# A change to a kernel

A Trainium2 kernel in raw Bass. Each change is traced through the code before it is run; then its result is given, and at the end why.

## The inputs

From the reference program:

~~~python
kernel_name = 'mk_macaron_d1_jaxref_r4_0318c1'
_drawn_inputs = setup_inputs
def setup_inputs(seed: int=0):
    np.random.seed(seed)
    _w = jnp.asarray
    def _L0_attn_setup():
        import jax, jax.numpy as jnp
        import numpy as np
        NUM_HEADS = 16
        ROPE_BASE = 10000.0
        QK_GAIN_INIT = 12.0
        EPS = 1e-06
        ROPE_MASK = jnp.asarray(np.tile([1.0, 0.0], NUM_HEADS // 2), dtype=jnp.float32)
        def _rope_cos_sin(seqlen, head_dim, dtype):
            half = head_dim // 2
            inv_freq = ROPE_BASE ** (-jnp.arange(0, half, dtype=jnp.float32) / half)
            theta = jnp.arange(seqlen, dtype=jnp.float32)[:, None] * inv_freq[None, :]
            return (jnp.cos(theta).astype(dtype), jnp.sin(theta).astype(dtype))
        def _apply_rope(t, cos, sin):
            d2 = t.shape[-1] // 2
            t1, t2 = (t[..., :d2], t[..., d2:])
            c = cos[None, :, None, :]
            s = sin[None, :, None, :]
            return jnp.concatenate([t1 * c - t2 * s, t1 * s + t2 * c], axis=-1)
        def _unit_norm(t):
            return t * jax.lax.rsqrt(jnp.sum(t * t, axis=-1, keepdims=True) + EPS)
        key = jax.random.key(seed)
        k0, k1, k2 = jax.random.split(key, 3)
        B, S, Dm = (2, 512, 512)
        x = jax.random.normal(k0, (B, S, Dm), dtype=jnp.float32)
        w_qkv = jax.random.normal(k1, (Dm, 3 * Dm), dtype=jnp.float32) * Dm ** (-0.5)
        w_out = jax.random.normal(k2, (Dm, Dm), dtype=jnp.float32) * Dm ** (-0.5)
        q_gain = jnp.full((NUM_HEADS,), QK_GAIN_INIT, dtype=jnp.float32)
        return {'x': x, 'w_qkv': w_qkv, 'w_out': w_out, 'q_gain': q_gain}
    _L0_attn_in = _L0_attn_setup()
    def _L0_ffn_setup():
        import jax, jax.numpy as jnp
        import numpy as np
        DIM_IN = 512
        DIM_HIDDEN = 2048
        key = jax.random.key(seed)
        k_x, k_g, k_u, k_d = jax.random.split(key, 4)
        s_in = 1.0 / np.sqrt(DIM_IN)
        s_hid = 1.0 / np.sqrt(DIM_HIDDEN)
        x = jax.random.normal(k_x, (4, 512, DIM_IN), dtype=jnp.float32)
        w_gate = jax.random.uniform(k_g, (DIM_HIDDEN, DIM_IN), jnp.float32, -s_in, s_in)
        w_up = jax.random.uniform(k_u, (DIM_HIDDEN, DIM_IN), jnp.float32, -s_in, s_in)
        w_down = jax.random.uniform(k_d, (DIM_IN, DIM_HIDDEN), jnp.float32, -s_hid, s_hid)
        return {'x': x, 'w_gate': w_gate, 'w_up': w_up, 'w_down': w_down}
    _L0_ffn_in = _L0_ffn_setup()
    _d = {'L0_attn_x': _L0_attn_in['x'], 'L0_attn_w_qkv': _L0_attn_in['w_qkv'], 'L0_attn_w_out': _L0_attn_in['w_out'], 'L0_attn_q_gain': _L0_attn_in['q_gain'], 'L0_ffn_w_gate': _L0_ffn_in['w_gate'], 'L0_ffn_w_up': _L0_ffn_in['w_up'], 'L0_ffn_w_down': _L0_ffn_in['w_down']}
    _x0 = _d['L0_attn_x']
    _d['L0_attn_x'] = jax.random.normal(jax.random.fold_in(jax.random.key(seed), 1), (8, 512, 512), dtype=_x0.dtype)
    del _x0
    return _d
def setup_inputs(seed=0):
    import zlib
    import numpy as np
    out = dict(_drawn_inputs(seed))
    spreads = {'L0_attn_q_gain': (12.0, 0.2)}
    factors = {}
    for name, (base, spread) in spreads.items():
        noise = np.random.default_rng([zlib.crc32(name.encode()), seed]).standard_normal(out[name].shape)
        drawn = base * np.exp(spread * noise) if base else spread * noise
        out[name] = jnp.asarray(drawn.astype(out[name].dtype))
    for name, factor in factors.items():
        out[name] = (out[name] * factor).astype(out[name].dtype)
    return out
~~~

## The kernel

This version passes the check below. Parts that the changes do not touch are left out, as marked.

~~~python
import concourse.bass as bass
from concourse import mybir
from concourse.alu_op_type import AluOpType as ALU
ACT = mybir.ActivationFunctionType
AX_X = mybir.AxisListType.X
RMAX = bass.bass_isa.ReduceOp.max
F32, F16, BF16, I32 = mybir.dt.float32, mybir.dt.float16, mybir.dt.bfloat16, mybir.dt.int32
P = 128
B, S, D, H = 8, 512, 512, 16
HD = D // H
HID = 2048
KC = D // P
TT = S // P
HC = HID // P
HH = H // 2
TH = S // 2
GH = 4
ST = 3 * HD
MR = 2 * GH
# ... lines 20 to 23 left out
LEAST = 2.0 ** -60
MASKED = -1e36
EXP_BITS = 0x7F800000
LN2 = 0.6931471805599453
def build(nc, x, w_qkv, w_out, q_gain, w_gate, w_up, w_down, rope, out):
    def sb(name, cols, dt):
        return nc.alloc_sbuf_tensor(name, [P, cols], dt)
    WG = sb("WG", 2 * KC * HID, F16)[:, :].rearrange("p (s k n) -> p s k n", s=2, k=KC)
    WU = sb("WU", 2 * KC * HID, F16)[:, :].rearrange("p (s k n) -> p s k n", s=2, k=KC)
    WD = sb("WD", 2 * HC * D, F16)[:, :].rearrange("p (s k n) -> p s k n", s=2, k=HC)
# ... lines 34 to 36 left out
    for name, words in (("xa", TT * D), ("xt", KC * S), ("ffn", 2 * TH + 2 * TH), ("xn", D), ("qt", HH * S // 2),
# ... lines 38 to 49 left out
    xa = words("xa").rearrange("p (t d) -> p t d", t=TT)
    xb = words("xb").rearrange("p (t d) -> p t d", t=TT)
    X = [xa, xb]
# ... lines 53 to 72 left out
    FAR = HC - 2
# ... lines 74 to 76 left out
    RAW = [arena[:, 2048 * (i + 1):2048 * (i + 2)].rearrange("p (i d) -> p i d", i=4) for i in range(4)]
    wide = WQ.rearrange("p s k n -> p (s k n)").bitcast(F32), WO.rearrange("p s k n -> p (s k n)").bitcast(F32)
    WD32 = [wide[q // 3][:, q % 3 * 4 * D:(q % 3 + 1) * 4 * D].rearrange("p (k n) -> p k n", n=D) for q in range(4)]
    assert at - KC * 3 * D >= place["work"][0] and place["kt"][0] + place["kt"][1] >= place["qt"][0] + D + FAR * TH
    RAWQ = arena[:, at - KC * 3 * D:at].rearrange("p (k n) -> p k n", k=KC)
    WDflat = WD.rearrange("p s k n -> p (s k n)").bitcast(F32)
    RAWD = [WDflat[:, HID * i:HID * (i + 1)] for i in range(4)]
    RAWO = words("xb")
    ident = sb("ident", P, F32)
    ident16 = sb("ident16", P, F16)
    identb = sb("identb", P, BF16)
    maskq = sb("maskq", P, BF16)
    ropet = sb("ropet", TT * 64, F32)
    ropev = ropet[:, :].rearrange("p (t c) -> p t c", t=TT)
    gain = sb("gain", 5 * H, F32)
# ... lines 92 to 98 stand in the diff
    qmax = sb("qmax", KC, F32)
    pick = sb("pick", GH, F32)
    dmax = sb("dmax", HC, F32)
    pgs = sb("pgs", HC, F32)
    gmax = sb("gmax", 3, F32)
    gall = sb("gall", 3, F32)
    gpow = sb("gpow", 3, F32)
    grec = sb("grec", 3, F32)
    gscale = sb("gscale", 3, F32)
    unscale = sb("unscale", 4, F32)
    stat = sb("stat", 6 * TT, F32)
    mv = sb("mv", 2 * TT, F32)
    var2 = sb("var2", TT, F32)
# ... lines 112 to 116 left out
    mneg = sb("mneg", TT * HH, F32)
    mst = sb("mst", TT * MR, F16)
    yrec = sb("yrec", GH * TT, F32)
    lnbias = sb("lnbias", 1, F32)
    psum = nc.alloc_psum_tensor("psum", [P, 8 * 512], F32)
    def ps(b, a=0, n=512):
        return psum[:, b * 512 + a:b * 512 + a + n]
    def ps16(b):
        return psum[:, b * 512:(b + 1) * 512].bitcast(F16)
    def wd_bank(m):
        return (0, 1, 2, 6, 7)[m % 5]
    QSEG = {3: 0, 2: 512, 0: 896, 1: 1024}
    KSEG = {0: 0, 1: 512, 3: 896, 2: 1024}
# ... lines 130 to 136 stand in the diff
        st_hi st_lo qt_ps kt_ps qt_ev kt_ev s1_ps smax_done mst_done mt_ps mt_copied mrow_done
        s2_ps exp_done cut_done phi_done plo_done pv_ps y_read ynorm_done yt_ps yt_hi yt_lo op_ps
        gu_ps tanh_done a_done gated h_hi h_lo down_done dve_chain pool_chain"""
    s = {n: nc.alloc_semaphore(n) for n in names.split()}
    STEPS = 2 * HC
    PARK = nc.dram_tensor("park", (2, TH, D), F32, kind="Internal").ap()
    EARLY, LATER = (2, 0, 1), (B - 3, 1, 0)
    HALVES = [(0, 0, 0), (0, 0, 1), EARLY, (1, 0, 0), (1, 0, 1), (0, 1, 0), (0, 1, 1), (2, 0, 0)]
    for b in range(3, B):
        HALVES += [h for h in ((b - 2, 1, 0), (b - 2, 1, 1), (b, 0, 0), (b, 0, 1)) if h != LATER]
    HALVES += [(B - 2, 1, 0), (B - 2, 1, 1), LATER, (B - 1, 1, 0), (B - 1, 1, 1)]
    steps = [(b, f, HC * th + c) for b, f, th in HALVES for c in range(HC)]
    place_of_step = {step: j for j, step in enumerate(steps)}
# ... lines 150 to 152 left out
        p, th = slot(b, u, t // 2)
        return X[p][:, 2 * th + t % 2, :]
    def xt_of(b, u, t):
        p, th = slot(b, u, t // 2)
        return XT[p][:, :, :, th * TH + t % 2 * P:th * TH + (t % 2 + 1) * P]
    def ffn_units(j):
# ... lines 159 to 162 left out
        units = [gate, up, down] if i % HC == 0 else [down, gate, up]
        if HC < j <= n:
            units[0] = units[0] + [("gated", j - 1)]
            units[1] = units[1] + [("parts", j - 1)]
        if down and i % HC == HC - 1:
# ... lines 168 to 171 left out
    def order():
        o = []
        pieces = []
        for j in range(HC):
            pieces += [[("gate", j)] + [("gated", j - 1)] * (j > 0), [("up", j)] + [("parts", j - 1)] * (j > 0)]
        pieces += [[("down", 0), ("gated", HC - 1)], [("down", 1), ("parts", HC - 1)]] + [[("down", j)] for j in range(2, HC - 2)]
        pieces += [piece for j in range(HC, len(steps) + 2) for piece in ffn_units(j)]
# ... lines 179 to 185 left out
        def put(*stages):
            if goal["count"] is not None:
                return
            for stage in stages:
                seen[stage] = at[0]
                o.append(stage)
                held[0] = stage[0] == "values" or held[0] and stage[0] != "y out"
        def normalize(after, b, u, tiles):
            stage = {}
            for i, t in enumerate(tiles):
                for n, name in zip(PACE, ("stats", "norm", "turn", "split")):
                    stage.setdefault(3 * i + n, []).append((name, b, u, t))
            for n in range(max(stage) + 1):
                side.append((after, sorted(stage.get(n, []), key=lambda x: ("split", "turn", "norm", "stats").index(x[0]))))
        def next_side():
            _, stages = side.pop(0)
            put(*stages)
            turned[:] = [stage for stage in stages if stage[0] == "turn"]
        def beside():
            if side and at[0] >= side[0][0] and not (held[0] and "turn" in [name for name, *_ in side[0][1]]):
                next_side()
        def piece(light=True):
            if at[0] == len(pieces) or goal["count"] is not None:
                return
            for name, j in [stage for stage in pieces[at[0]] if stage[0] == "gate"]:
                b, f, i = steps[j]
                while i % HC == 0 and ("split", b, 2 * f, 2 * (i // HC) + 1) not in seen:
                    next_side()
            put(*pieces[at[0]])
            at[0] += 1
            if later and at[0] >= later[0][0]:
                put(later.pop(0)[1])
            for name, j in [stage for stage in pieces[at[0] - 1] if stage[0] == "residual"]:
                b, f, i = steps[j]
                th = i // HC
                tiles = (2 * th, 2 * th + 1)
                if (b, f, th) == EARLY:
                    put(("store", "x1", b, th))
                    later.append((at[0] + 3, ("load", "x", 1, 1)))
# ... lines 225 to 227 left out
                else:
                    put(("store", "out", b, th))
                    after = {(0, 1): (2, 1, 1), (B - 2, 0): (B - 3, 2, 0)}.get((b, th), (b + 2, 0, th))
                    if after[0] < B and (b, f, th) != LATER:
                        later.append((at[0] + 3, ("load", ("x", "x1", "x2")[after[1]], after[0], after[2])))
# ... lines 233 to 244 left out
        def bank3(*stages):
            while turned and goal["count"] is None:
                piece()
            put(*stages)
# ... lines 249 to 251 left out
        def projections(b, hf, w):
            for t in range(TT + 1):
                if t < TT:
                    until(("split", b, 1, t))
                    put(("qkv", b, hf, t))
                if t:
                    put(("unit", b, hf, t - 1))
                if t < TT:
                    put(("qk out", b, hf, t))
                fill(w["qk"] if t else w["qk first"])
                if t == 0 and hf:
                    bank3(("y turn", b, 0, 1))
                if t < TT:
                    put(("v out", b, hf, t))
                if t == TT:
                    fill(w["ends"])
                if t:
                    put(("stack", b, hf, t - 1))
                    fill(w["stack"])
                    bank3(("stack turn", b, hf, t - 1), ("stack out", b, hf, t - 1))
# ... lines 272 to 274 left out
        def maxima(b, hf, h, w):
            put(("scores max", b, hf, h))
            for bank in range(3):
                fill(w, False)
                put(("row max", b, hf, h, bank))
        def max_group(b, hf, g, w):
            put(("maxima", b, hf, g))
            fill(w["maxima"])
            bank3(("max rows", b, hf, g))
            fill(w["max rows"])
            put(("max rows copy", b, hf, g))
        def heads(b, hf, w):
# ... lines 287 to 289 left out
            for h in range(HH):
                put(("scores", b, hf, h), ("exp", b, hf, h, 0))
                fill(w["scores"])
                put(("exp", b, hf, h, 1))
# ... lines 294 to 296 left out
                put(("exp high", b, hf, h, 0))
                if h:
                    put(("y out", b, hf, h - 1))
                fill(w["high"])
                put(("exp high", b, hf, h, 1))
                if h:
                    put(("y norm", b, hf, h - 1))
                put(("exp low", b, hf, h, 0))
                fill(w["low"], False)
                put(("exp low", b, hf, h, 1))
                if h == GH:
                    bank3(("y turn", b, hf, 0))
# ... lines 309 to 314 left out
            if hf == 0:
                bank3(("values", b, hf, HH - 1))
                fill(w["end values"])
                put(("y out", b, hf, HH - 1), ("y norm", b, hf, HH - 1))
        def out(b, w):
            put(("out part", b, 0))
            bank3(("values", b, 1, HH - 1))
            fill(w["out 0"])
            put(("y out", b, 1, HH - 1), ("y norm", b, 1, HH - 1), ("out part", b, 1))
            fill(w["out 1"])
            bank3(("y turn", b, 1, 1))
            put(("out part", b, 2))
            fill(w["out 2"])
            for t in range(TT - 1):
                put(("out", b, t), ("out residual", b, t))
            fill(w["out 3"])
            if goal["count"] is None:
                normalize(at[0], b, 2, (0, 1) if b != B - 3 else (2, 3))
            put(("out part", b, TT - 1), ("out", b, TT - 1), ("out residual", b, TT - 1))
            if b == B - 3:
                put(("store", "x2", b, 0))
                if goal["count"] is None:
                    later.append((at[0] + 3, ("load", "x", B - 1, 0)))
        def attention(b):
            w = FEW if b in SHORT else MANY
            for hf in range(2):
                projections(b, hf, w)
                heads(b, hf, w)
# ... lines 343 to 359 stand in the diff
        late.update({37 + 2 * k: [("magnitude", 0, k)] for k in range(KC)})
        late.update({45: [("magnitude", 1, 0)], 47: [("scales", 0, 0)], 50: [("weights", 1, 0)]})
        late.update({53 + 2 * g: [("pickers", g)] for g in range(GH)})
        late.update({52 + 4 * k: [("weights", 0, k)] for k in range(KC)})
        while ("split", 0, 1, 1) not in seen or at[0] < first_piece[2, 0, HC] - 12:
            piece()
            put(*late.get(at[0], []))
            if at[0] == first_piece[0, 0, STEPS - 8]:
                normalize(at[0], 2, 0, (2, 3))
                normalize(at[0], 1, 0, (0, 1))
        for b in range(B):
            if b:
                if b - 1 != B - 3:
# ... lines 373 to 375 left out
            end = first_piece[b, 1, 0 if b != B - 3 else HC] - 3 * LEFT
# ... lines 377 to 388 left out
    MANY = {"qk": 1.88, "qk first": 1, "ends": 3, "stack": 2, "v first": 1.25, "turned": 1, "max first": 0.4,
            "maxima": 1, "max rows": 1, "scores": 1, "exp": 1.5, "high": 1, "low": 1, "max": 1,
            "head": 1, "end": 1, "end values": 1, "out 0": 1, "out 1": 2, "out 2": 1, "out 3": 1}
    FEW = {"qk": 1, "qk first": 2, "ends": 2.4, "stack": 2, "v first": 1, "turned": 1, "max first": 0.32,
           "maxima": 1, "max rows": 1, "scores": 0.8, "exp": 1.2, "high": 0.8, "low": 0.8, "max": 0.56,
           "head": 0.56, "end": 1, "end values": 1, "out 0": 1.25, "out 1": 1.25, "out 2": 1, "out 3": 1.5}
    ORDER = order()
    norms = [stage[1:] for stage in ORDER if stage[0] == "norm"]
    place_of_norm = {norm: k for k, norm in enumerate(norms)}
# ... lines 398 to 401 left out
    def head_no(b, hf, h):
        return b * H + hf * HH + h
# ... lines 404 to 412 left out
    def loaded(what):
        th = 0 if what in LOADS[0] else 1
        return f"x_in{th}", 16 * (LOADS[th].index(what) + 1)
    def stored(what):
        th = 0 if what in STORES[0] else 1
        return f"stored{th}", 16 * (STORES[th].index(what) + 1)
    def run(stages):
        for stage in ORDER:
            if stage[0] in stages:
                stages[stage[0]](*stage[1:])
    with nc.Block() as block:
        @block.sync
# ... lines 425 to 440 stand in the diff
            sp.wait_ge(s["w_tr"], 8)
            sp.dma_start(RAWO.rearrange("p (k n) -> p k n", k=KC), w_out.rearrange("(k p) n -> p k n", p=P)).then_inc(s["out_in"], 16)
            sp.wait_ge(s["pro_lo"], 1)
            sp.wait_ge(s["xn_done"], TT)
            sp.dma_start(xb[:, 0:2, :], half_of(x[1], 0)).then_inc(s["x_in0"], 16)
            sp.dma_start(xb[:, 2:4, :], half_of(x[2], 1)).then_inc(s["x_in1"], 16)
            def store(kind, b, th):
                what = kind, b, th
                if kind == "out":
                    name, k = half_done(b, 1, th)
                    sp.wait_ge(s[name], k)
                    (p, at), to = slot(b, 2, th), half_of(out[b], th)
                elif kind == "x1":
                    name, k = half_done(b, 0, th)
                    sp.wait_ge(s[name], k)
                    (p, at), to = slot(b, 0, th), PARK[0].rearrange("(t p) d -> p t d", p=P)
                else:
                    sp.wait_ge(s["x2_done"], TT * b + 2 * th + 2)
                    (p, at), to = (b % 2, th), PARK[1].rearrange("(t p) d -> p t d", p=P)
                sp.dma_start(to, X[p][:, 2 * at:2 * at + 2, :]).then_inc(s[stored(what)[0]], 16)
            def load(kind, b, th):
                what = kind, b, th
                if kind == "x1":
                    name, k = stored(what)
                    sp.wait_ge(s[name], k)
                    gone, at, of = ("out", 0, 1), (b % 2, th), PARK[0].rearrange("(t p) d -> p t d", p=P)
                elif kind == "x2":
                    name, k = stored(what)
                    sp.wait_ge(s[name], k)
                    gone, at, of = ("out", B - 2, 0), slot(b, 2, th), PARK[1].rearrange("(t p) d -> p t d", p=P)
                else:
                    gone = {(1, 1): ("x1", 2, 1), (B - 1, 0): ("x2", B - 3, 0)}.get((b, th), ("out", b - 2, th))
                    at, of = slot(b, 0, th), half_of(x[b], th)
                name, k = stored(gone)
                sp.wait_ge(s[name], k)
                p, half = at
                sp.dma_start(X[p][:, 2 * half:2 * half + 2, :], of).then_inc(s[loaded(what)[0]], 16)
            run({"store": store, "load": load})
            for th in range(2):
                sp.wait_ge(s[f"stored{th}"], 16 * len(STORES[th]))
        @block.gpsimd
        def _(pool):
            n = [0]
            def link(ins):
                n[0] += 1
                ins.then_inc(s["pool_pro"], 1)
                pool.wait_ge(s["pool_pro"], n[0])
            for m in (ident, ident16, identb, maskq):
                link(nc.gpsimd.memset(m[:, :], 0.0))
            link(nc.gpsimd.memset(mhalf[:, :], -0.5))
            rows = pick[ST:ST + MR, :]
            link(nc.gpsimd.memset(rows, 4096.0))
            link(nc.gpsimd.affine_select(out=rows, in_=rows, compare_op=ALU.is_ge, fill=0.0, base=0, pattern=[[-2, GH]], channel_multiplier=1))
            link(nc.gpsimd.affine_select(out=rows, in_=rows, compare_op=ALU.is_ge, fill=0.0, base=1, pattern=[[2, GH]], channel_multiplier=-1))
            link(nc.gpsimd.memset(mst[:, :], 0.0))
            link(nc.gpsimd.memset(halves("v"), 1.0))
            for m in (ident, ident16, identb):
                link(nc.gpsimd.affine_select(out=m[:, :], in_=m[:, :], compare_op=ALU.not_equal, fill=1.0,
                                             base=0, pattern=[[-1, P]], channel_multiplier=1))
            nc.gpsimd.affine_select(out=maskq[:, :], in_=maskq[:, :], compare_op=ALU.is_ge, fill=MASKED,
                                    base=0, pattern=[[-1, P]], channel_multiplier=1).then_inc(s["c_made"], 1)
# ... lines 502 to 504 left out
            def stats(b, u, t):
                pool.wait_ge(s["var_ready"], place_of_norm[b, u, t] + 1)
                nc.gpsimd.tensor_tensor(rstd[:, t:t + 1], var2[:, t:t + 1], mhalf[:, 0:1], ALU.pow).then_inc(s["rstd_ready"], 1)
            def qkv_out(b, hf, t):
                c = slice(16 * (t % 2), 16 * (t % 2) + 16)
                pool.wait_ge(s["ssq_ready"], tile_no(b, hf, t) + 1)
                nc.gpsimd.tensor_tensor(rn[:, c], ss2[:, c], mhalf[:, :], ALU.pow).then_inc(s["r_ready"], 1)
            def rotate(b, hf, t):
# ... lines 513 to 517 left out
                def table(a, w):
                    return ropev[:, t, a:a + w].unsqueeze(1).broadcast_to([P, HH, w])
                nc.gpsimd.tensor_tensor(U, ev, table(0, HD), ALU.mult)
                nc.gpsimd.tensor_tensor(W[:, :, 0:hw], ev[:, :, hw:HD], table(HD, hw), ALU.mult)
                turns[0] += 1
                nc.gpsimd.tensor_tensor(W[:, :, hw:HD], ev[:, :, 0:hw], table(HD + hw, hw), ALU.mult).then_inc(s["pool_chain"], 1)
# ... lines 524 to 530 left out
                pool.wait_ge(s["exp_done"], 2 * k + m + 1)
                if m:
                    zero(P32[:, KSEG[1]:KSEG[1] + P].unsqueeze(1), 1)
                    zero(P32[:, KSEG[3]:KSEG[3] + 2 * P].rearrange("p (a n) -> p a n", a=2), 2).then_inc(s["cut_done"], 1)
                else:
                    zero(P32[:, 0:P].unsqueeze(1), 1).then_inc(s["cut_done"], 1)
            def wd_scales(*_):
                pool.wait_ge(s["gmax_in"], 1)
                nc.gpsimd.partition_all_reduce(gall[:, 0:1], gmax[:, 0:1], P, RMAX).then_inc(s["gmax_all"], 1)
            def scales(*_):
                pool.wait_ge(s["gmax_in"], 3)
                nc.gpsimd.partition_all_reduce(gall[:, 1:3], gmax[:, 1:3], P, RMAX).then_inc(s["gmax_all"], 1)
            run({"stats": stats, "qk out": qkv_out, "unit": rotate, "exp": exp, "wd scales": wd_scales, "scales": scales})
# ... lines 544 to 551 stand in the diff
            def w_out(j):
                act.wait_ge(s["w_tr"], j + 1)
                W = WG if j < 4 else WU
                for k in range(KC):
                    nc.scalar.activation(W[:, 0, k, (j % 4) * 512:(j % 4 + 1) * 512], ps((j % 2) * 4 + k), ACT.Copy).then_inc(s["w_hi"], 1)
            def wait(name, k):
                act.wait_ge(s[name], k)
            def wd_out(m):
                act.wait_ge(s["dn_tr"], m + 1)
                q, t = m // 4, m % 4
                nc.scalar.activation(WD32[q][:, :, t * P:(t + 1) * P], ps(wd_bank(m)).rearrange("p (k n) -> p k n", n=P), ACT.Copy).then_inc(s["dn_st"], 1)
            def wd_parts(k):
                act.wait_ge(s["scales"], 1)
# ... lines 565 to 570 left out
            def split(b, u, t):
                act.wait_ge(s["xt_ps"], place_of_norm[b, u, t] + 1)
                th = t // 2
                if (b, u, th) == (1, 0, 1):
                    act.wait_ge(s["gu_ps"], place_of_step[2, 0, 2 * HC - 1] + 1)
                elif (b, u, th) == (2, 1, 1):
                    act.wait_ge(s["gu_ps"], place_of_step[0, 1, 2 * HC - 1] + 1)
                elif (b, u, th) == (B - 1, 0, 0):
                    act.wait_ge(s["op_ps"], TT * (B - 2))
                elif (b, u, th) == (B - 3, 2, 0):
                    act.wait_ge(s["gu_ps"], place_of_step[B - 2, 1, HC - 1] + 1)
                elif u == 0 and b > 1 and (b, th) != (2, 1):
                    act.wait_ge(s["gu_ps"], place_of_step[b - 2, 1, HC * (th + 1) - 1] + 1)
# ... lines 584 to 613 left out
            def exp(b, hf, h, m):
# ... lines 615 to 618 left out
                nc.scalar.activation(P32[:, c], ps(0, 0, SW)[:, c], ACT.Exp, bias=lnbias[:, 0:1], scale=hscale[:, c1:c1 + 1]).then_inc(s["exp_done"], 1)
# ... lines 620 to 628 left out
            def gated(j):
                c = steps[j][2] % HC
# ... lines 631 to 633 left out
                nc.scalar.activation(fH[j % 2], ps(4 + j % 2, 0, TH), ACT.Tanh, scale=tscale[:, c:c + 1]).then_inc(s["tanh_done"], 1)
            def parts(j):
                act.wait_ge(s["gated"], j + 1)
                if j >= HC:
                    act.wait_ge(s["down_done"], j - 1)
                nc.scalar.activation(H2(j)[0], fH[j % 2], ACT.Copy).then_inc(s["h_hi"], 1)
            def weights(out_, k):
                if out_:
                    act.wait_ge(s["scales"], 2)
# ... lines 643 to 645 left out
                    nc.scalar.activation(WQ[:, 0, k], RAWQ[:, k], ACT.Copy, scale=gscale[:, 1:2]).then_inc(s["pro_hi"], 1)
            run({"pickers": pickers, "w rows": scale_rows, "w out": w_out, "wd out": wd_out, "wd parts": wd_parts, "split": split, "qk out": qk_out, "v out": v_out, "stack": stack, "stack out": stack_out, "max rows": max_rows,
                 "weights": weights, "exp": exp, "exp high": exp_high, "y turn": y_turn, "gated": gated, "parts": parts})
        @block.vector
        def _(dve):
            V_ = nc.vector
            n = [0]
            def link(ins):
                n[0] += 1
                ins.then_inc(s["dve_pro"], 1)
                dve.wait_ge(s["dve_pro"], n[0])
            def power_of_two(out, in_):
# ... lines 658 to 686 stand in the diff
                dve.wait_ge(s[name], k)
            def chained(ins):
                links[0] += 1
                ins.then_inc(s["dve_chain"], 1)
                dve.wait_ge(s["dve_chain"], links[0])
            def stats(b, u, t):
                th = t // 2
                if (b, u, th) in ((2, 1, 1), (B - 3, 2, 0)):
                    wait(*loaded((f"x{u}", b, th)))
                elif u == 2:
                    dve.wait_ge(s["x2_done"], TT * b + t + 1)
                elif u == 1:
                    dve.wait_ge(s["x1_done"], half_done(b, 0, th)[1] - 1 + t % 2)
                else:
                    wait(*loaded(("x", b, th)))
                chained(V_.bn_stats(stat[:, 6 * t:6 * t + 6], x_of(b, u, t)))
                chained(V_.bn_aggr(mv[:, 2 * t:2 * t + 2], stat[:, 6 * t:6 * t + 6]))
                V_.tensor_scalar(var2[:, t:t + 1], mv[:, 2 * t + 1:2 * t + 2], LN_EPS, 2.0 ** -18, ALU.add, ALU.mult).then_inc(s["var_ready"], 1)
            xn_reader = [None, None]
# ... lines 706 to 711 stand in the diff
                V_.tensor_scalar(xn[i], x_of(b, u, t), mv[:, 2 * t:2 * t + 1], rstd[:, t:t + 1], ALU.subtract, ALU.mult).then_inc(s["xn_done"], 1)
            def split(b, u, t):
                dve.wait_ge(s["xt_hi"], place_of_norm[b, u, t] + 1)
                xt = xt_of(b, u, t)
                V_.tensor_tensor(xt[:, 1], ps(3).rearrange("p (k n) -> p k n", k=KC), xt[:, 0], ALU.subtract).then_inc(s["xt_lo"], 1)
            def gated(j):
                g, u = ps(4 + j % 2, 0, TH), ps(4 + j % 2, TH, TH)
                dve.wait_ge(s["tanh_done"], j + 1)
                V_.scalar_tensor_tensor(out=fH[j % 2], in0=fH[j % 2], scalar=1.0, in1=g, op0=ALU.add, op1=ALU.mult).then_inc(s["a_done"], 1)
                dve.wait_ge(s["a_done"], j + 1)
                V_.scalar_tensor_tensor(out=fH[j % 2], in0=fH[j % 2], scalar=2.0 ** -50, in1=u, op0=ALU.mult, op1=ALU.mult).then_inc(s["gated"], 1)
            def parts(j):
                dve.wait_ge(s["h_hi"], j + 1)
                V_.tensor_tensor(H2(j)[1], fH[j % 2], H2(j)[0], ALU.subtract).then_inc(s["h_lo"], 1)
            def residual(j):
                b, f, i = steps[j]
                dve.wait_ge(s["down_done"], j + 1)
                name, _ = half_done(b, f, i // HC)
                for t in (2 * (i // HC), 2 * (i // HC) + 1):
                    V_.scalar_tensor_tensor(out=x_of(b, 2 * f, t), in0=ps(6 + t % 2), scalar=unscale[:, 0:1], in1=x_of(b, 2 * f, t),
                                            op0=ALU.mult, op1=ALU.add).then_inc(s[name], 1)
            def qk_out(b, hf, t):
                c = slice(16 * (t % 2), 16 * (t % 2) + 16)
                dve.wait_ge(s["sq_done"], tile_no(b, hf, t) + 1)
                chained(V_.tensor_reduce(ss[:, c], qn[t % 2].rearrange("p (h c) -> p h c", c=HD), AX_X, ALU.add))
                V_.tensor_scalar(ss2[:, c], ss[:, c], QK_EPS, 2.0 ** -24, ALU.add, ALU.mult).then_inc(s["ssq_ready"], 1)
            def v_out(b, hf, t):
                dve.wait_ge(s["vhi_done"], tile_no(b, hf, t) + 1)
                V_.scalar_tensor_tensor(out=V[:, t, :, 0:HD], in0=ps(1, 0, 256).rearrange("p (h c) -> p h c", c=HD), scalar=2.0 ** -17,
                                        in1=V[:, t, :, HD:2 * HD], op0=ALU.mult, op1=ALU.subtract).then_inc(s["vlo_done"], 1)
            def unit(b, hf, t):
# ... lines 743 to 745 left out
                chained(V_.tensor_tensor(rn[:, 16 * b2:16 * b2 + HH], rn[:, 16 * b2:16 * b2 + HH], gain[:, 4 * H + hf * HH:4 * H + (hf + 1) * HH], ALU.mult))
                V_.tensor_tensor(qn[b2].rearrange("p (h c) -> p h c", c=HD), qs[b2].rearrange("p (h c) -> p h c", c=HD),
                                 rn[:, 16 * b2:16 * b2 + 16].unsqueeze(2).broadcast_to([P, 2 * HH, HD]), ALU.mult).then_inc(s["qn_done"], 1)
# ... lines 749 to 758 left out
            def row_max(b, hf, h, bank):
                dve.wait_ge(s["s1_ps"], 3 * head_no(b, hf, h) + bank + 1)
                for t in QBANKS[bank]:
                    ins = V_.tensor_reduce(mnegv[:, t, h:h + 1], ps(0, QSEG[t], (t + 1) * P), AX_X, ALU.max, negate=True)
                ins.then_inc(s["smax_done"], 1)
            def maxima(b, hf, g):
# ... lines 765 to 769 left out
                chained(V_.tensor_scalar(mstv[:, :, :, 0], src, 2.0 ** -12, None, ALU.mult))
                V_.scalar_tensor_tensor(out=mstv[:, :, :, 1], in0=src, scalar=2.0 ** -12, in1=mstv[:, :, :, 0], op0=ALU.mult, op1=ALU.subtract).then_inc(s["mst_done"], 1)
            def max_rows(b, hf, g):
                dve.wait_ge(s["mt_copied"], group_no(b, hf, g) + 1)
                V_.tensor_copy(QT[ST:ST + MR, g * GH + 1:(g + 1) * GH, :],
                               QT[ST:ST + MR, g * GH, :].unsqueeze(1).broadcast_to([MR, GH - 1, S])).then_inc(s["mrow_done"], 1)
# ... lines 776 to 781 left out
            def y_out(b, hf, h):
# ... lines 783 to 789 left out
                V_.reciprocal(yrec[:, h % GH * TT:(h % GH + 1) * TT], yp[:, :, 2 * HD]).then_inc(s["dve_chain"], 1)
                chained(V_.tensor_copy(yv, yp[:, :, 0:HD]))
                V_.tensor_tensor(yv, yp[:, :, HD:2 * HD], yv, ALU.add).then_inc(s["y_read"], 1)
            def y_norm(b, hf, h):
                dve.wait_ge(s["y_read"], head_no(b, hf, h) + 1)
                yv, rec = Yf[:, :, h % GH, :], yrec[:, h % GH * TT:(h % GH + 1) * TT]
                V_.tensor_tensor(yv, yv, rec.unsqueeze(2).broadcast_to([P, TT, HD]), ALU.mult).then_inc(s["ynorm_done"], 1)
# ... lines 797 to 799 left out
            def out_residual(b, t):
                dve.wait_ge(s["op_ps"], TT * b + t + 1)
                x_t = X[b % 2][:, t, :]
                V_.scalar_tensor_tensor(out=x_t, in0=ps(OUT_BANK[t]), scalar=unscale[:, 2:3], in1=x_t, op0=ALU.mult, op1=ALU.add).then_inc(s["x2_done"], 1)
            def wd_max(q):
                dve.wait_ge(s["dn_st"], 4 * q + 4)
                pro_link(V_.tensor_reduce(dmax[:, 4 * q:4 * q + 4], WD32[q], AX_X, ALU.max, apply_absolute_value=True))
                if q == 3:
                    pro_link(V_.tensor_tensor(pgs[:, :], dmax[:, :], pgu[:, :], ALU.mult))
                    V_.tensor_reduce(gmax[:, 0:1], pgs[:, :], AX_X, ALU.max).then_inc(s["gmax_in"], 1)
            def wd_scales(*_):
                dve.wait_ge(s["gmax_all"], 1)
                power_of_two(gpow[:, 0:1], gall[:, 0:1])
                pro_link(V_.reciprocal(grec[:, 0:1], gpow[:, 0:1]))
                pro_link(V_.tensor_scalar(unscale[:, 0:1], gpow[:, 0:1], 2.0 ** -14, None, ALU.mult))
                pro_link(V_.tensor_scalar(gscale[:, 0:1], grec[:, 0:1], 2.0 ** 13, None, ALU.mult))
                V_.tensor_scalar(pgs[:, :], pgu[:, :], gscale[:, 0:1], None, ALU.mult).then_inc(s["scales"], 1)
                dve.wait_ge(s["scales"], 1)
            def wd_parts(k):
                dve.wait_ge(s["wd_hi"], k + 1)
                V_.scalar_tensor_tensor(out=WD[:, 1, k, :], in0=WD32[k // 4][:, k % 4, :], scalar=pgs[:, k:k + 1], in1=WD[:, 0, k, :], op0=ALU.mult, op1=ALU.subtract).then_inc(s["wd_lo"], 1)
            def magnitude(out_, k):
                wait("out_in" if out_ else "qkv_in", 16)
                if out_:
                    pro_link(V_.tensor_reduce(gmax[:, 2:3], RAWO, AX_X, ALU.max, apply_absolute_value=True))
                else:
                    pro_link(V_.tensor_reduce(qmax[:, k:k + 1], RAWQ[:, k], AX_X, ALU.max, apply_absolute_value=True))
            def scales(*_):
                V_.tensor_reduce(gmax[:, 1:2], qmax[:, :], AX_X, ALU.max).then_inc(s["gmax_in"], 2)
                dve.wait_ge(s["gmax_all"], 2)
                power_of_two(gpow[:, 1:3], gall[:, 1:3])
                pro_link(V_.reciprocal(grec[:, 1:3], gpow[:, 1:3]))
                pro_link(V_.tensor_scalar(unscale[:, 1:2], gpow[:, 1:2], 2.0 ** -22, None, ALU.mult))
                pro_link(V_.scalar_tensor_tensor(out=unscale[:, 2:3], in0=gpow[:, 1:2], scalar=2.0 ** -18, in1=gpow[:, 2:3], op0=ALU.mult, op1=ALU.mult))
                V_.tensor_scalar(gscale[:, 1:3], grec[:, 1:3], 2.0 ** 13, None, ALU.mult).then_inc(s["scales"], 1)
                dve.wait_ge(s["scales"], 2)
            def weights(out_, k):
                dve.wait_ge(s["pro_hi"], 1 if out_ else k + 2)
# ... lines 838 to 844 stand in the diff
        @block.tensor
        def _(pe):
            T_ = nc.tensor
            def three(o, lhs, rhs, first, last):
                T_.matmul(o, lhs(0), rhs(0), start=first, stop=False)
                T_.matmul(o, lhs(0), rhs(1), start=False, stop=False)
                return T_.matmul(o, lhs(1), rhs(0), start=False, stop=last)
# ... lines 852 to 858 stand in the diff
                    wait(*reader[bank])
                reader[bank] = last
            def turn(b, u, t):
                k, bank = place_of_norm[b, u, t], 3
                pe.wait_ge(s["xn_done"], k + 1)
                take(bank, "xt_lo", k + 1)
                for kc in range(KC):
                    ins = T_.transpose(ps(bank, kc * P, P), xn[xn_of(b, u, t)][:, kc * P:(kc + 1) * P], ident[:, :])
                ins.then_inc(s["xt_ps"], 1)
            def w_turn(j):
                pe.wait_ge(s["wscaled"], j + 1)
# ... lines 870 to 875 stand in the diff
            def wd_turn(m):
                q, t = m // 4, m % 4
                if m == 0:
                    pe.wait_ge(s["down_in"], 64)
                    pe.wait_ge(s["w_lo"], 32)
                if m >= 5:
                    pe.wait_ge(s["dn_st"], m - 4)
                for i in range(4):
                    ins = T_.transpose(ps(wd_bank(m), i * P, P), RAWD[t][:, (4 * q + i) * P:(4 * q + i + 1) * P], ident[:, :])
                ins.then_inc(s["dn_tr"], 1)
            def half_product(j, W, at):
                b, f, i = steps[j]
                c = i % HC
                p, th = slot(b, 2 * f, i // HC)
                for kc in range(KC):
                    ins = three(ps(4 + j % 2, at, TH), lambda q: W[:, q, kc, c * P:(c + 1) * P],
                                lambda q: XT[p][:, q, kc, th * TH:(th + 1) * TH], kc == 0, kc == KC - 1)
                return ins
            def gate(j):
# ... lines 895 to 900 stand in the diff
            def up(j):
                half_product(j, WU, TH).then_inc(s["gu_ps"], 1)
            def down(j):
                c = steps[j][2] % HC
                pe.wait_ge(s["h_lo"], j + 1)
                if j < HC:
                    pe.wait_ge(s["wd_lo"], j + 1)
                if j and c == 0:
                    b, f, i = steps[j - 1]
                    wait(*half_done(b, f, i // HC))
                for t in range(2):
                    ins = three(ps(6 + t), lambda q: H2(j)[q][:, t * P:(t + 1) * P], lambda q: WD[:, q, c, :], c == 0, c == HC - 1)
                ins.then_inc(s["down_done"], 1)
            def qkv(b, hf, t):
# ... lines 915 to 920 left out
                elif hf:
                    pe.wait_ge(s["phi_done"], 2 * head_no(b, 1, 0))
                    reader[2] = None
# ... lines 924 to 938 left out
            def stack_turn(b, hf, t):
                i = tile_no(b, hf, t)
                pe.wait_ge(s["st_lo"], i + 1)
                take(2, "qt_ev", i + 1)
# ... lines 943 to 945 left out
                take(3, "kt_ev", i + 1)
# ... lines 947 to 966 left out
            def max_rows(b, hf, g):
                k = group_no(b, hf, g)
                pe.wait_ge(s["mst_done"], k + 1)
                take(3, "mt_copied", k + 1)
# ... lines 971 to 987 left out
            def values(b, hf, h):
                k = head_no(b, hf, h)
                pe.wait_ge(s["plo_done"], 2 * (k + 1))
                take(3, "y_read", k + 1)
# ... lines 992 to 997 left out
            def y_turn(b, hf, g):
                k = group_no(b, hf, g)
                pe.wait_ge(s["ynorm_done"], GH * (k + 1))
                take(3, "yt_lo", k + 1)
# ... lines 1002 to 1015 left out
            def out_product(b, t):
                pe.wait_ge(s["yt_lo"], group_no(b + 1, 0, 0))
                out_chunks(b, t, [KC - 1]).then_inc(s["op_ps"], 1)
                if t == 3:
                    reader[2] = "x2_done", TT * b + 4
            run({"w turn": w_turn, "wd turn": wd_turn, "turn": turn, "gate": gate, "up": up, "down": down, "qkv": qkv, "stack turn": stack_turn, "scores max": scores_max,
                 "max rows": max_rows, "scores": scores, "values": values, "y turn": y_turn,
# ... lines 1023 to 1031 left out
def kernel(**inputs):
# ... lines 1033 to 1037 left out
    for name in _INS:
        a = np.ascontiguousarray(inputs[name])
        arrays[f"in_{name}"] = a
        args.append(nc.dram_tensor(f"in_{name}", a.shape, F32, kind="ExternalInput").ap())
    arrays["rope_table"] = rope_table()
    args.append(nc.dram_tensor("rope_table", (S, 64), F32, kind="ExternalInput").ap())
    args.append(nc.dram_tensor("out", (B, S, D), F32, kind="ExternalOutput").ap())
# ... lines 1045 to 1047 left out
~~~

## The check

Each version is built for the chip and then run in the instruction-level simulator with its race detector on. The run must end, and the outputs must be finite and agree with the reference within bounds. A version can fail by a data race, a semaphore race, a deadlock, NaN or inf, wrong values, a read of memory that it has not written, or a refusal by the build. The simulator fills memory that was never written with NaN and refuses most reads of bytes that still belong to an earlier tile.

## Change 1, to the kernel above

~~~diff
--- before.py
+++ after.py
@@ -92,7 +92,6 @@
     hscale = sb("hscale", H, F32)
     wmax = sb("wmax", 32, F32)
     wpow = sb("wpow", 32, F32)
-    wrec = sb("wrec", 32, F32)
     wscale = sb("wscale", 32, F32)
     tscale = sb("tscale", HC, F32)
     pgu = sb("pgu", HC, F32)
@@ -130,7 +129,7 @@
     QBANKS, KBANKS = ((3,), (2, 0), (1,)), ((0,), (1, 3), (2,))
     PCOLS = (slice(0, 512), slice(512, SW))
     OUT_BANK = (2, 0, 1, 2)
-    names = """c_in raw0 raw1 raw2 raw3 down_in qkv_in out_in c_made wscaled wsent w_tr w_hi w_lo
+    names = """c_in raw0 half0 raw1 raw2 raw3 down_in qkv_in out_in c_made wscaled wsent w_tr w_hi w_lo
         dn_tr dn_st gmax_in gmax_all scales wd_hi wd_lo sel_done pro_hi pro_lo dve_pro pool_pro
         x_in0 x_in1 stored0 stored1 x1_done x2_done out_ready var_ready rstd_ready xn_done xt_ps xt_hi xt_lo
         qk_ps v_ps qs_done sq_done vhi_done vlo_done ssq_ready r_ready qn_done rope_done
@@ -343,17 +342,23 @@
             out(b, w)
         put(("w scales", 0), ("w rows", 0), ("w scales", 1))
         for j in range(8):
+            if j == 6:
+                put(("split", 0, 0, 0))
             if j + 2 < 8:
                 put(("w scales", j + 2))
             if j + 1 < 8:
                 put(("w rows", j + 1))
             put(("w turn", j))
+            if j == 4:
+                put(("stats", 0, 0, 0), ("stats", 0, 0, 1))
+            if j == 5:
+                put(("norm", 0, 0, 0), ("turn", 0, 0, 0), ("norm", 0, 0, 1))
             if j == 7:
-                put(("stats", 0, 0, 0), ("stats", 0, 0, 1), ("norm", 0, 0, 0), ("turn", 0, 0, 0), ("norm", 0, 0, 1))
+                put(("turn", 0, 0, 1), ("split", 0, 0, 1))
             put(("w out", j))
-        put(("split", 0, 0, 0), ("turn", 0, 0, 1), ("split", 0, 0, 1))
         normalize(24, 0, 0, (2, 3))
         late = {n + 1: [("wd turn", n), ("wd out", n)] + [("wd max", n // 4)] * (n % 4 == 3) for n in range(HC)}
+        late[3].append(("gains",))
         late[19] = [("wd scales", 0)]
         for k in range(HC):
             late[20 + k] = [("wd parts", k)]
@@ -425,16 +430,20 @@
         def _(sp):
             def half_of(batch, th):
                 return batch[th * TH:(th + 1) * TH, :].rearrange("(t p) d -> p t d", p=P)
-            sp.dma_start(ropev, rope.rearrange("(t p) c -> p t c", p=P)).then_inc(s["c_in"], 16)
-            sp.dma_start(gain[:, 0:H], q_gain.rearrange("(a n) -> a n", a=1).broadcast_to([P, H])).then_inc(s["c_in"], 16)
             for j in range(8):
-                w = (w_gate if j < 4 else w_up)[(j % 4) * 512:(j % 4 + 1) * 512, :]
+                w = (w_gate if j < 4 else w_up)[(j % 4) * 512:(j % 4 + 1) * 512, :].rearrange("(i p) d -> p i d", p=P)
                 if j >= 4:
                     sp.wait_ge(s["w_tr"], j - 3)
-                sp.dma_start(RAW[j % 4], w.rearrange("(i p) d -> p i d", p=P)).then_inc(s[f"raw{j % 4}"], 16)
-                if j in (4, 5):
-                    th = j - 4
-                    sp.dma_start(xa[:, 2 * th:2 * th + 2, :], half_of(x[0], th)).then_inc(s[f"x_in{th}"], 16)
+                if j == 0:
+                    for i in (0, 2):
+                        sp.dma_start(RAW[0][:, i:i + 2, :], w[:, i:i + 2, :]).then_inc(s["raw0" if i == 0 else "half0"], 16)
+                else:
+                    sp.dma_start(RAW[j % 4], w).then_inc(s[f"raw{j % 4}"], 16)
+                if j == 3:
+                    for th in range(2):
+                        sp.dma_start(xa[:, 2 * th:2 * th + 2, :], half_of(x[0], th)).then_inc(s[f"x_in{th}"], 16)
+                    sp.dma_start(ropev, rope.rearrange("(t p) c -> p t c", p=P)).then_inc(s["c_in"], 16)
+                    sp.dma_start(gain[:, 0:H], q_gain.rearrange("(a n) -> a n", a=1).broadcast_to([P, H])).then_inc(s["c_in"], 16)
             for t in range(4):
                 sp.dma_start(RAWD[t], w_down[t * P:(t + 1) * P, :]).then_inc(s["down_in"], 16)
             sp.dma_start(RAWQ, w_qkv.rearrange("(k p) n -> p k n", p=P)).then_inc(s["qkv_in"], 16)
@@ -544,8 +553,10 @@
         @block.scalar
         def _(act):
             def scale_rows(j):
-                act.wait_ge(s["wsent"], j + 1)
+                act.wait_ge(s["wsent"], j + 2 if j else 1)
                 for i in range(4):
+                    if j == 0 and i == 2:
+                        act.wait_ge(s["wsent"], 2)
                     c, r = 4 * j + i, RAW[j % 4][:, i, :]
                     ins = nc.scalar.activation(r, r, ACT.Copy, scale=wscale[:, c:c + 1])
                 ins.then_inc(s["wscaled"], 1)
@@ -658,29 +669,35 @@
                 link(V_.tensor_scalar(out, in_, LEAST, None, ALU.max))
                 link(V_.tensor_scalar(out.bitcast(I32), out.bitcast(I32), EXP_BITS, None, ALU.bitwise_and))
             link(V_.memset(lnbias[:, :], 14 * LN2))
-            dve.wait_ge(s["c_in"], 32)
-            g0, g1, g2, g3, g4 = (gain[:, i * H:(i + 1) * H] for i in range(5))
-            link(V_.tensor_scalar(g1.bitcast(I32), g0.bitcast(I32), 0x7FFFFFFF, None, ALU.bitwise_and))
-            power_of_two(g2, g1)
-            link(V_.reciprocal(g3, g2))
-            link(V_.tensor_tensor(g4, g0, g3, ALU.mult))
-            link(V_.tensor_scalar(hscale[:, :], g2, 2.0 ** -24, None, ALU.mult))
             def w_scales(j):
-                c = slice(4 * j, 4 * j + 4)
-                dve.wait_ge(s[f"raw{j % 4}"], 16 * (j // 4 + 1))
-                link(V_.tensor_reduce(wmax[:, c], RAW[j % 4], AX_X, ALU.max, apply_absolute_value=True))
-                power_of_two(wpow[:, c], wmax[:, c])
-                link(V_.reciprocal(wrec[:, c], wpow[:, c]))
-                V_.tensor_scalar(wscale[:, c], wrec[:, c], 2.0 ** 13, None, ALU.mult).then_inc(s["wsent"], 1)
+                for i in range(0, 4, 2 if j == 0 else 4):
+                    if j:
+                        c, rows = slice(4 * j, 4 * j + 4), RAW[j % 4]
+                        dve.wait_ge(s[f"raw{j % 4}"], 16 * (j // 4 + 1))
+                    else:
+                        c, rows = slice(i, i + 2), RAW[0][:, i:i + 2, :]
+                        dve.wait_ge(s["half0" if i else "raw0"], 16)
+                    link(V_.tensor_reduce(wmax[:, c], rows, AX_X, ALU.max, apply_absolute_value=True))
+                    link(V_.tensor_scalar(wpow[:, c], wmax[:, c], LEAST, 2.0 ** -13, ALU.max, ALU.mult))
+                    link(V_.tensor_scalar(wpow[:, c].bitcast(I32), wpow[:, c].bitcast(I32), EXP_BITS, None, ALU.bitwise_and))
+                    V_.reciprocal(wscale[:, c], wpow[:, c]).then_inc(s["wsent"], 1)
+                if j == 7:
+                    link(V_.tensor_scalar(tscale[:, :], wpow[:, 0:HC], 2.0 ** -10, None, ALU.mult))
+                    link(V_.scalar_tensor_tensor(out=pgu[:, :], in0=wpow[:, 0:HC], scalar=2.0 ** 31, in1=wpow[:, HC:2 * HC], op0=ALU.mult, op1=ALU.mult))
             def w_out(j):
                 W = WG if j < 4 else WU
                 for k in range(KC):
                     dve.wait_ge(s["w_hi"], 4 * j + k + 1)
                     c = slice((j % 4) * 512, (j % 4 + 1) * 512)
                     V_.tensor_tensor(W[:, 1, k, c], ps((j % 2) * 4 + k), W[:, 0, k, c], ALU.subtract).then_inc(s["w_lo"], 1)
-                if j == 7:
-                    link(V_.tensor_scalar(tscale[:, :], wpow[:, 0:HC], 2.0 ** -23, None, ALU.mult))
-                    link(V_.scalar_tensor_tensor(out=pgu[:, :], in0=wpow[:, 0:HC], scalar=2.0 ** 5, in1=wpow[:, HC:2 * HC], op0=ALU.mult, op1=ALU.mult))
+            def gains(*_):
+                dve.wait_ge(s["c_in"], 32)
+                g0, g1, g2, g3, g4 = (gain[:, i * H:(i + 1) * H] for i in range(5))
+                link(V_.tensor_scalar(g1.bitcast(I32), g0.bitcast(I32), 0x7FFFFFFF, None, ALU.bitwise_and))
+                power_of_two(g2, g1)
+                link(V_.reciprocal(g3, g2))
+                link(V_.tensor_tensor(g4, g0, g3, ALU.mult))
+                link(V_.tensor_scalar(hscale[:, :], g2, 2.0 ** -24, None, ALU.mult))
             pro_link = link
             links = [0]
             def wait(name, k):
@@ -706,6 +723,8 @@
             def norm(b, u, t):
                 k, i = place_of_norm[b, u, t], xn_of(b, u, t)
                 dve.wait_ge(s["rstd_ready"], k + 1)
+                if (b, u, t) == (0, 0, 0):
+                    dve.wait_ge(s["w_tr"], 6)
                 if xn_reader[i]:
                     wait(*xn_reader[i])
                 xn_reader[i] = "xt_ps", k + 1
@@ -838,7 +857,7 @@
                 W, raw, c = ((WO, RAWO, 2) if out_ else (WQ[:, :, k:k + 1], RAWQ[:, k], 1))
                 V_.scalar_tensor_tensor(out=W[:, 1].rearrange("p k n -> p (k n)"), in0=raw, scalar=gscale[:, c:c + 1],
                                         in1=W[:, 0].rearrange("p k n -> p (k n)"), op0=ALU.mult, op1=ALU.subtract).then_inc(s["pro_lo"], 1)
-            run({"w scales": w_scales, "w out": w_out, "wd max": wd_max, "wd scales": wd_scales, "wd parts": wd_parts, "magnitude": magnitude, "scales": scales, "weights": weights,
+            run({"gains": gains, "w scales": w_scales, "w out": w_out, "wd max": wd_max, "wd scales": wd_scales, "wd parts": wd_parts, "magnitude": magnitude, "scales": scales, "weights": weights,
                  "stats": stats, "norm": norm, "split": split, "gated": gated, "parts": parts, "residual": residual,
                  "qk out": qk_out, "v out": v_out, "unit": unit, "stack": stack, "stack out": stack_out, "row max": row_max,
                  "maxima": maxima, "max rows copy": max_rows, "exp low": exp_low, "y norm": y_norm, "y out": y_out, "y turn": y_turn, "out residual": out_residual})
@@ -852,7 +871,7 @@
             pe.wait_ge(s["c_made"], 1)
             def wait(name, k):
                 pe.wait_ge(s[name], k)
-            reader = {2: None, 3: ("w_lo", 28)}
+            reader = {2: None, 3: ("w_lo", 20)}
             scored = [None]
             def take(bank, *last):
                 if reader[bank]:
@@ -870,6 +889,8 @@
                 if j >= 2:
                     pe.wait_ge(s["w_lo"], 4 * (j - 1))
                 for k in range(KC):
+                    if j == 6 and k == 3:
+                        take(3, "w_lo", 28)
                     for i in range(4):
                         ins = T_.transpose(ps((j % 2) * 4 + k, i * P, P), RAW[j % 4][:, i, k * P:(k + 1) * P], ident[:, :])
                 ins.then_inc(s["w_tr"], 1)
@@ -895,6 +916,8 @@
                 b, f, i = steps[j]
                 if j >= 2:
                     pe.wait_ge(s["gated"], j - 1)
+                if j in (0, 1, 12):
+                    pe.wait_ge(s["w_lo"], 29 + j if j < 2 else 32)
                 if i % HC == 0:
                     pe.wait_ge(s["xt_lo"], place_of_norm[b, 2 * f, 2 * (i // HC) + 1] + 1)
                 half_product(j, WG, 0)
~~~

### Trace

Step 1, the hunks in order.
- `wrec` is removed.
- Semaphore `half0` is added.
- `order()`: stats, norm, turn and split for tiles (0,0,0) and (0,0,1) move in among the `w` stages j=4..7, and `("gains",)` goes on `late[3]`.
- SP: the rope, gain and x loads move after j=3, and raw chunk 0 is split into two DMAs (`raw0`, `half0`).
- ACT `scale_rows`: `wsent` thresholds become 1, 2, then j+2.
- DVE: `w_scales` is rewritten, `tscale` and `pgu` move to j==7 there, and the gain arithmetic becomes `gains`.
- `norm(0,0,0)` also waits `w_tr` 6.
- DVE `run` gains one entry.
- PE: `reader[3]` starts at `("w_lo", 20)`, `w_turn(6)` takes bank 3 at k=3, and `gate` waits on `w_lo` for j 0, 1, 12.

Step 2, `wrec` and the arithmetic. The old chain was wpow = pow2(max(w, LEAST)), wscale = 2^13/wpow. Now wpow' = exponent bits of max(w, LEAST)·2^-13, and wscale = 1/wpow', the same value. `tscale`: wpow'·2^-10 = wpow·2^-23, equal. `pgu`: 2^31·2^-26 = 2^5, equal. The smallest wpow' is 2^-73, still normal in fp32. The I32 view is used with `bitwise_and` alone, as in `power_of_two`. No printed line still reads `wrec`.

Step 3, counts for chunk 0. SP puts 16 on `raw0` (rows 0:2) and 16 on `half0` (rows 2:4). Chunk 4 waits `w_tr` 1, then takes `raw0` to 32, and `w_scales(4)` waits 16*(4//4+1)=32. Could chunk 4 fill the first wait, or land over an unfinished half? `w_tr` 1 follows `wscaled` 1, which follows `wsent` 2, which follows `half0` 16. Both halves have landed.
`wsent`: chunk 0 gives 1 and 2, chunk 1 gives 3, chunk 7 gives 9. `scale_rows(1)` waits 3, `scale_rows(7)` waits 9. While ACT rewrites rows 0 and 1 in place, DVE reduces rows 2:4, disjoint bytes. Each `wscale` slice is written before its increment.

Step 4, same-engine DVE dependencies. Reduce, max/mult and mask are each `link`ed. The reciprocal is not followed by a wait, but the next DVE instruction does not read `wscale`. At j==7 both operations read `wpow`, every slice of which was linked. Both results are linked before later use in `wd_max` and by ACT; ACT's `gated` comes after gate 0, which waits `w_lo` 29, later on DVE.

Step 5, the new order.
j=4: ws6, wr5, wt4, stats 0, stats 1, wo4.
j=5: ws7, wr6, wt5, norm 0, turn 0, norm 1, wo5.
j=6: split 0, wr7, wt6, wo6.
j=7: wt7, turn 1, split 1, wo7.
Does a cycle form? norm 0 waits `w_tr` 6, that is wt5, which needs `wscaled` 6 (ACT wr5, before wo4) and `w_lo` 16 (wo3). DVE has issued both wo3 and wo4 before norm 0. Turn 0 needs `xn_done` 1 and `w_lo` 20 (wo4). ACT split 0 comes after wo5 and needs `xt_ps` 1; wo5 needs `w_tr` 6. wt6 at k=3 waits `xt_lo` 1, from DVE split 0 after wo5, needing `xt_hi` 1. None of these needs wt6. wt7 needs `wscaled` 8, from wr7 after ACT split 0, and `w_lo` 24 (wo5). Turn 1 needs `w_lo` 28 from wo6, which needs `w_tr` 7. ws7 needs `raw3` 32, hence `w_tr` 4, already reachable. The graph has no cycle. `x_in0` is issued after chunk 3 with no wait before it, so stats cannot block.

Step 6, bank 3. Even chunks use banks 0..3, odd ones 4..7. Chunk 4 at k=3 ends with `w_lo` 4·4+3+1=20, the new initial reader. Turn 0 waits for it and sets `xt_lo` 1. In wt6, `take(3, "w_lo", 28)` waits `xt_lo` 1; chunk 6's k=3 subtract is number 28. Turn 1 waits 28 and sets `xt_lo` 2. Every DVE read follows the matching ACT read through `w_hi` or `xt_hi`, so one wait covers both readers. For k=0..2 of wt6, `w_lo` 20 covers banks 0..2.

Step 7, banks 4 and 5 and the weights at the first gates. Split 1 now precedes wo7, so `xt_lo` no longer implies `w_lo` 32. Gate 0 writes bank 4, last read by subtract 4·7+0+1=29; gate 1 writes bank 5, last read by 30. The added wait is 29+j. Banks 6, 7 and 0..2 for `wd_turn` wait `w_lo` 32 at m==0; down stages come later on PE.
WU columns: up 0..3 need chunk 4 (20), up 4..7 chunk 5 (24), up 8..11 chunk 6 (28), up 12..15 chunk 7 (32). Gate 12 waits 32, and the others lie below 29. WG is complete at 16.

Step 8, SBUF aliasing. `RAW[i]` is arena 2048(i+1)..2048(i+2). The printed list gives xa 2048, xt 2048, ffn 1024, xn 512 words, then qt; placed in that order, xt is RAW[0], ffn and xn fall in 4096..5632, inside RAW[1], and qt starts at 5632. The assertion's `place["qt"][0] + D` suggests a second xn at 5632..6144, also inside RAW[1]; the defining lines are left out. RAW[1]'s last PE read is wt5, `w_tr` 6, exactly the norm wait. XT writes to RAW[0] follow `xt_ps` 1, issued by PE after wt4; the Trainium skill states that matmuls complete in program order. xa at 0..2048 touches no RAW slot, so its earlier load overwrites none.

Step 9, `gains`. `late[3]` exists (n=2), and later `update` calls use keys 37 and above. The one-element stage unpacks through `*stage[1:]`. `c_in` reaches 32 from exactly two DMAs. Printed users of `gain` and `hscale` are `unit` and `exp`, in attention; `ropet` is read in `rotate`, on the Pool. ACT has passed `scales` 1 by then, a DVE increment after the linked gains. Pickers' body is left out; they start at piece 53, also after that wait. Pool's rotate body is left out in part, so its own wait is not visible.

Step 10, weighing. All counts and dependency chains close. The riskiest new access is norm writing xn over RAW[1] while weight turns run; `dve.wait_ge(s["w_tr"], 6)` closes it under the inferred layout. The second risk, gate 0 against the readers of bank 4, is closed by the 29+j wait. The remaining doubt rests in the hidden placement of the second xn. The forecast is a pass.

Verdict before the run: it passes the check (chance of passing: 88 in 100).

### Result

The version passed the check.

## Why change 1 passed

A near version failed with a semaphore race:

~~~text
SemaphoreRace: DVE (I-7420) waits for semaphore $101 raw0 >= 16, which can be met by SP (I-52) (incremented it to 16) and also by SP (I-53) (incremented it to 32): on hardware the wait may pass after either.
~~~

From that version to this one:

~~~diff
--- before.py
+++ after.py
@@ -130,5 +130,5 @@
     PCOLS = (slice(0, 512), slice(512, SW))
     OUT_BANK = (2, 0, 1, 2)
-    names = """c_in raw0 raw1 raw2 raw3 down_in qkv_in out_in c_made wscaled wsent w_tr w_hi w_lo
+    names = """c_in raw0 half0 raw1 raw2 raw3 down_in qkv_in out_in c_made wscaled wsent w_tr w_hi w_lo
         dn_tr dn_st gmax_in gmax_all scales wd_hi wd_lo sel_done pro_hi pro_lo dve_pro pool_pro
         x_in0 x_in1 stored0 stored1 x1_done x2_done out_ready var_ready rstd_ready xn_done xt_ps xt_hi xt_lo
@@ -437,5 +437,5 @@
                 if j == 0:
                     for i in (0, 2):
-                        sp.dma_start(RAW[0][:, i:i + 2, :], w[:, i:i + 2, :]).then_inc(s["raw0"], 16)
+                        sp.dma_start(RAW[0][:, i:i + 2, :], w[:, i:i + 2, :]).then_inc(s["raw0" if i == 0 else "half0"], 16)
                 else:
                     sp.dma_start(RAW[j % 4], w).then_inc(s[f"raw{j % 4}"], 16)
@@ -674,8 +674,8 @@
                     if j:
                         c, rows = slice(4 * j, 4 * j + 4), RAW[j % 4]
-                        dve.wait_ge(s[f"raw{j % 4}"], 48 if j == 4 else 16 * (j // 4 + 1))
+                        dve.wait_ge(s[f"raw{j % 4}"], 16 * (j // 4 + 1))
                     else:
                         c, rows = slice(i, i + 2), RAW[0][:, i:i + 2, :]
-                        dve.wait_ge(s["raw0"], 8 * i + 16)
+                        dve.wait_ge(s["half0" if i else "raw0"], 16)
                     link(V_.tensor_reduce(wmax[:, c], rows, AX_X, ALU.max, apply_absolute_value=True))
                     link(V_.tensor_scalar(wpow[:, c], wmax[:, c], LEAST, 2.0 ** -13, ALU.max, ALU.mult))
~~~

The easiest place to break was chunk 0, now loaded by two DMAs issued with no wait between them. DVE reduces rows 0:2 once the first has landed, so that wait must count one DMA only. `then_inc(s["raw0" if i == 0 else "half0"], 16)` and `dve.wait_ge(s["half0" if i else "raw0"], 16)` ensure this.

The near version put both DMAs on `raw0` and waited for 8·i+16, that is 16 and then 32. Its message names the first wait: `raw0 >= 16` can be met by SP I-52 or by I-53. The DMA skill page gives the mechanism: each DMA adds its 16 piecewise as engines finish, and two in flight on one semaphore can fill a count together before the earlier has landed. Rows 0:2 could then be reduced while stale.

Reuse by chunk 4 is safe. SP waits `w_tr` 1 first, which follows `wscaled` 1, `wsent` 2 and `half0` 16, and so also DVE's first `raw0` wait. The chunk 4 wait is again 16·(4//4+1)=32, where the near version needed 48. The rule comes from the message and that page; the simulator's pass does not prove the chip run, which is not run.

The trace in hindsight. The forecast was right. Step 3 decided it: it gave each half its own semaphore count, asked whether chunk 4 could fill the first wait, and closed that through `w_tr` 1, `wscaled` 1, `wsent` 2 and `half0` 16. It did not spell out the hazard of sharing one semaphore that the near version shows.

The recount agrees: `wsent` ends at 9, bank 3 is free at `w_lo` 20 and 28, gates 0 and 1 wait 29 and 30.

Step 8 rested on left-out lines for the order of the arena and on a guess for the second xn; step 9 left part of the Pool's `rotate` unseen. For the simulator's schedule, the pass settles both doubts.

To carry over. When one DMA load is split so that compute can start on the first part, check that each part in flight has its own semaphore, and that any later reuse of that semaphore is ordered after the earlier waits or after the increments that they counted.
